# A change to a kernel

A Trainium2 kernel in raw Bass. Each change is traced through the code before it is run; then its result is given, and at the end why.

## The inputs

From the reference program:

~~~python
kernel_name = 'mk_adaln_ffn_d1_seqx_r4_1088e7'
~~~

The reference program's inputs, by name, type and shape:

~~~text
x: float32 [64, 64, 512]
itok_B_0_7: int32 [64]
L0_cond_weights: float32 [8, 64, 64]
L0_ffn_gate_w: float32 [8, 512]
L0_ffn_expert_fc1: float32 [8, 352, 512]
L0_ffn_expert_fc2: float32 [8, 352, 512]
L0_ffn_expert_proj: float32 [8, 512, 352]
L0_ffn_shared_fc1: float32 [1408, 512]
L0_ffn_shared_fc2: float32 [1408, 512]
L0_ffn_shared_proj: float32 [512, 1408]
L0_ffn_shared_gate_w: float32 [1, 512]
~~~

## The kernel

This version passes the check below. Parts that the changes do not touch are left out, as marked.

~~~python
from contextlib import ExitStack
import concourse.bass as bass
from concourse import mybir
ALU = mybir.AluOpType
ACT = mybir.ActivationFunctionType
AX_X = mybir.AxisListType.X
F32 = mybir.dt.float32
F32R = mybir.dt.float32r
BF16 = mybir.dt.bfloat16
I32 = mybir.dt.int32
U32 = mybir.dt.uint32
P = 128
# ... lines 13 to 16 left out
TILES = TOKENS // P
# ... lines 18 to 21 left out
KC = C // P
E = 8
F = 352
FCH = [(0, 128), (128, 128), (256, 96)]
FS = 1408
SCH = FS // P
# ... lines 28 to 33 stand in the diff
BT = 4
BLOCKS = TILES // BT
BN = BT * P
TS = 256
HALVES = 2 * TOKENS // P + E - 1
WHOLE = 2 * TOKENS // TS
SINGLE = HALVES - 2 * WHOLE
XT = WHOLE + SINGLE
GROUPS = SINGLE - 1
TAIL = 2 + 4 * GROUPS + 2
KEYS = []
for _n in range(XT):
# ... lines 46 to 52 left out
CHOICES = 2 * TILES
# ... lines 54 to 62 left out
PREP = TILES - 3 * LATE
FORM_OF = {P1: 0, P2: 1, P4: 2, P6: 3, P7: 4, P5: 5, P3: 6}
GRP = 8
THR = TOKENS // TS
# ... lines 67 to 69 left out
for _name, _n in (("ident", P), ("before", P), ("rev", E * TILES), ("col", P), ("pidx", 1),
                  ("choice_tile", CHOICES), ("thr", THR), ("key", XT), ("single_key", XT)):
# ... lines 72 to 74 left out
def build_program(nc, x, subj, cond_w, gates, ew12, ewp, sw12, swp, consts, out):
# ... lines 76 to 84 left out
    with ctx:
        def sb(name, shape, dt):
            return ctx.enter_context(nc.sbuf_tensor(name, shape, dt))
        def sem(name):
            return ctx.enter_context(nc.semaphore(name))
# ... lines 90 to 109 left out
        w12_hi = sb("w12_hi", [P, SHARED_MOST * UP], F32R)
        w12_lo = sb("w12_lo", [P, SHARED_MOST * UP], F32R)
# ... lines 112 to 115 left out
        raw12 = sb("raw12", [P, 2 * E_UP], F32)
# ... lines 117 to 122 left out
        g_sb = sb("g_sb", [P, 2 * BN], F32)
        h_sb = sb("h_sb", [P, 2 * BN], F32)
# ... lines 125 to 133 left out
        ex_x_hi, ex_x_lo = ex_x
# ... lines 135 to 160 left out
        raw_up = [r[:, 0:UP].rearrange("p (k h f) -> p k h f", k=KC, h=2) for r in (raw12, rawp)]
        w_sums = raw12[:, UP:2 * UP].rearrange("p (q k f) -> p q k f", q=4, k=2)
        w_forms = raw12[:, 2 * UP:2 * UP + PRODUCTS * SLOT].rearrange("p (q s k f) -> p s q k f", q=PRODUCTS, s=2, k=2)
# ... lines 164 to 166 left out
        def temp(*shape, dt=F32, parts=P):
# ... lines 168 to 171 left out
            a = raw12[0:parts, free_at[0]:free_at[0] + words]
            free_at[0] += words
            assert free_at[0] <= 2 * E_UP
# ... lines 175 to 180 left out
        small = temp(8, TILES)
        cmp_thr = temp(E, THR)
        percnt = temp(15, E)
        cmp_tile = temp(XT, E - 1, parts=1)
        te_f = temp(XT, parts=1)
        single_f = temp(XT, parts=1)
# ... lines 187 to 194 left out
        is_lane = pick_bf[:, 0:2 * GRP * P].rearrange("p (u g n) -> p u g n", u=2, g=GRP)
        is_half = pick_bf[:, 2 * GRP * P:GRP * (2 * P + HALVES)].rearrange("p (g n) -> p g n", g=GRP)
        def const(name, parts=P):
# ... lines 198 to 203 stand in the diff
        late_bank = bank_o + bank_h[3:]
        lead_bank = bank_t + bank_o
        consts_in = sem("consts_in")
# ... lines 207 to 245 left out
        class Ffn:
            def __init__(self, n):
                self.raw_loaded = [sem(f"{n}_raw{i}") for i in range(6)]
                self.w_hi = sem(f"{n}_w_hi")
                self.w_lo = sem(f"{n}_w_lo")
# ... lines 251 to 254 left out
                self.g_ready = sem(f"{n}_g_ready")
                self.h_mul = sem(f"{n}_h_mul")
                self.h_hi = sem(f"{n}_h_hi")
                self.h_lo = sem(f"{n}_h_lo")
                self.o_full = sem(f"{n}_o_full")
                self.o_kept = sem(f"{n}_o_kept")
# ... lines 261 to 266 stand in the diff
        y_stored = [sem("y_stored0"), sem("y_stored1")]
        picked_in = [sem(f"picked_in{u}") for u in range(4)]
        pick_half = sem("pick_half")
# ... lines 270 to 309 left out
        def all_y_stored(eng):
            for u in range(2):
                eng.wait_ge(y_stored[u], 16 * ((XT + 1 - u) // 2))
        def shared_pieces(n, q):
# ... lines 314 to 327 stand in the diff
            def front_load(t, u):
                sp.dma_start(x_tiles[:, u, :], x_rows[bass.ds(t * P, P), :]).then_inc(fx_loaded[u], 16)
            def front_store(t, u):
# ... lines 331 to 354 left out
            def load_raw(n, q):
                f, ch = shared[n], PARTS[n][q]
                if q:
                    sp.dma_start(raw12[:, q * UP:(q + 1) * UP], sw12[ch]).then_inc(f.raw_loaded[q], 16)
# ... lines 359 to 416 left out
            def load_expert(i, u):
                e = sp.value_load(tile_expert[0:1, bass.ds(i, 1)], min_val=0, max_val=E - 1)
                sp.dma_start(raw12[:, u * E_UP:(u + 1) * E_UP], ew12[bass.ds(e, 1), :, :].rearrange("e p n -> (e p) n")
# ... lines 420 to 423 left out
                sp.dma_start(rawp[0:FCH[2][1], u * E_DOWN + 2 * C:(u + 1) * E_DOWN], w[2 * P:F, :]).then_inc(ex.raw_loaded[u], 16)
            sp.wait_ge(routing_done, 1)
            sp.wait_ge(shared[0].w_lo, 2 * len(PARTS[0]))
# ... lines 427 to 438 left out
            def load_late_wp(g):
                at = (g + 1) % TEAMS * TEAM * C
                for part, w in enumerate((wp_hi, wp_lo)):
                    sp.dma_start(w[:, at:at + TEAM * C].bitcast(F32), late_down[:, part, g * TEAM * C:(g + 1) * TEAM * C]
# ... lines 443 to 452 left out
                sp.dma_start(half_rows(out_rows, b, t), res_halves[t]).then_inc(late.res_out[t], 16)
            def store_whole(i, q, u):
                sp.wait_ge(ex.o_kept, 2 * (i + 1))
# ... lines 456 to 462 stand in the diff
                store_whole(i, q, u)
            def single_and_whole(i, g, q):
# ... lines 465 to 476 left out
            with sp.Fori(0, (XT - 7 - TAIL) // 2) as it:
# ... lines 478 to 480 left out
            for i in range(XT - 7, XT - 2):
                whole_step(i, i - SINGLE, i % 2)
                if i in (XT - 6, XT - 5):
                    load_late_x(0, i - XT + 6)
# ... lines 485 to 487 left out
            store_whole(XT - 2, XT - 2 - SINGLE, 1)
            sp.wait_ge(late.down_stored, 16 * LATE)
            load_late_wp(0)
            sp.wait_ge(ex.h_full, 3 * XT)
            for p in (P5, P2, P4, P3):
                load_late_w(0, p)
            store_whole(XT - 1, XT - 1 - SINGLE, 0)
            for b in range(HBLOCKS):
                for j in range(LATE):
                    n = b * LATE + j
# ... lines 498 to 504 stand in the diff
                        else:
                            load_late_res(b, 1)
# ... lines 507 to 527 left out
        def _(pool):
# ... lines 529 to 543 left out
            nc.gpsimd.tensor_tensor(maps_lo[:, :, :], maps[:, :, :], maps_hi[:, :, :], ALU.subtract).then_inc(maps_split, 1)
# ... lines 545 to 548 left out
            def late_sums(j):
# ... lines 550 to 554 left out
                nc.gpsimd.tensor_tensor(s1, a21, a22, ALU.add).then_inc(late.summed, 1)
                nc.gpsimd.tensor_tensor(s3, a11, a21, ALU.subtract).then_inc(late.summed, 1)
                pool.wait_ge(late.summed, sums + 1)
                nc.gpsimd.tensor_tensor(s2, s1, a11, ALU.subtract).then_inc(late.summed, 1)
                pool.wait_ge(late.summed, sums + 3)
                nc.gpsimd.tensor_tensor(s4, a12, s2, ALU.subtract).then_inc(late.summed, 1)
                nc.gpsimd.dma_start(down_raw, swp[PARTS[1][j]]).then_inc(late.down_in, 16)
            def late_split(hi, lo, source, n):
                nc.gpsimd.tensor_copy(hi, source).then_inc(late.split_hi, 1)
                pool.wait_ge(late.split_hi, n + 1)
                nc.gpsimd.tensor_tensor(lo, source, hi, ALU.subtract).then_inc(late.split_lo, 1)
# ... lines 566 to 571 left out
            def late_split_raw(j):
# ... lines 573 to 575 left out
                nc.gpsimd.dma_start(late_up[j], raw12[:, 2 * UP:2 * UP + PRODUCTS * SLOT]).then_inc(late.up_stored, 16)
# ... lines 577 to 584 left out
            for t in range(LEAD, TILES):
                j, part = divmod(t - PREP - 1, 3)
# ... lines 587 to 596 left out
                j, part = divmod(t - PREP, 3)
                pool.wait_ge(blk_ready, 4 * (t - LEAD + 1))
                if t == PREP - 1:
                    pool.wait_ge(shared[0].w_lo, 2 * len(PARTS[0]))
# ... lines 601 to 640 left out
            pool.wait_ge(ex.rows_loaded[0], 32 * ((XT + 1) // 2) - 16 * SINGLE)
            pool.wait_ge(ex.t_done, 2 * XT)
            pool.wait_ge(ex.h_lo, 3 * XT)
# ... lines 644 to 649 left out
        def _(pe):
            def front_map(t, k, bank):
# ... lines 652 to 654 left out
                pe.matmul(bank[:, :], wblk[:, k % 4, :], x_tiles[:, k % 4, :], start=True, stop=True).then_inc(cond_done, 1)
# ... lines 656 to 702 left out
            def product(dst, stat, moving, first, last, small=None):
                (sh, sl), (mh, ml) = stat, moving
                for i, (a, m) in enumerate(((sh, mh), (sh, ml), (sl, mh))):
                    mm = pe.matmul(dst, a, m, start=(first and i == 0), stop=(last and i == 2))
                    if small:
                        small(i)
                return mm
            def first_chunk():
                f = shared[0]
                pe.wait_ge(frow_ready, LEAD)
                pe.wait_ge(f.w_lo, 1)
# ... lines 714 to 731 left out
            def shared_stage1(n, b, between=None, front=0):
# ... lines 733 to 738 left out
                for j in range(1 if first and n == 0 else 0, chunks):
                    if isinstance(b, int) and b == 0:
                        pe.wait_ge(f.w_lo, 2 * j + 1)
# ... lines 742 to 761 left out
            def shared_row(n, b, r, front=0):
# ... lines 763 to 766 left out
                for j in range(chunks):
                    if r == 0:
                        pe.wait_ge(f.h_lo, b * chunks + j + 1)
                        if isinstance(b, int) and b == 0:
                            pe.wait_ge(f.w_lo, 2 * j + 2)
# ... lines 772 to 777 left out
                    if front and r < 3 and j >= 1:
                        if r == 0 and j == 1:
                            pe.wait_ge(f.h_mul, b * chunks + chunks - 1)
# ... lines 781 to 815 left out
            for r in range(BT):
                if r == 2:
                    pe.wait_ge(routing_done, 1)
                    pe.wait_ge(ex.rows_loaded[0], 32)
                    for k in range(2):
# ... lines 821 to 843 stand in the diff
                for ks in ((0, 1), (2,)):
                    pe.wait_ge(ex.h_lo, 3 * i + ks[-1] + 1)
                    for r in range(2):
                        c = slice(r * P, (r + 1) * P)
                        for k in ks:
                            fn = FCH[k][1]
                            w = slice(u * E_DOWN + k * C, u * E_DOWN + (k + 1) * C)
                            def small(pas, at=3 * (2 * r + k)):
                                q = at + pas
                                if ks != (2,) and q < row_tiles * KC:
                                    transpose_rows(ex, 2 * (i + 1), q // KC, rows[:, 2 * (1 - u) + q // KC, :], (q % KC,),
                                                   3 - row_tiles)
                            m = product(bank_o[r][:, :], (h_hi[0:fn, k, c], h_lo[0:fn, k, c]),
                                        (wp_hi[0:fn, w], wp_lo[0:fn, w]), k == 0, k == 2, small)
                        if ks == (2,):
                            m.then_inc(ex.o_full, 1)
            def whole_step(i, u, loaded, row_tiles=2):
                expert_stage1(i, u)
                pe.wait_ge(ex.rows_loaded[1 - u], loaded)
# ... lines 863 to 878 stand in the diff
                for j, (f0, fn) in enumerate(FCH):
# ... lines 880 to 886 stand in the diff
                    w = slice(j * C, (j + 1) * C)
                    m = product(bank_o[0][:, :], (h_hi[0:fn, 3 + j, 0:P], h_lo[0:fn, 3 + j, 0:P]),
                                (wp_hi[0:fn, w], wp_lo[0:fn, w]), j == 0, j == 2)
                m.then_inc(ex.o_full, 2)
            def single_and_whole(i, g, loaded, loaded_next):
                pe.wait_ge(ex.rows_loaded[1], loaded)
# ... lines 893 to 899 stand in the diff
                        if k == KC - 1:
                            m.then_inc(ex.h_full, 1)
                    if k == 0:
# ... lines 903 to 915 left out
            with pe.Fori(0, (XT - 1 - TAIL) // 2) as it:
                whole_step(TAIL + 2 * it, 0, 32 * it + 16 * TAIL + 32)
                whole_step(TAIL + 1 + 2 * it, 1, 32 * it + before + 64)
            expert_stage1(XT - 1, 0)
            expert_stage2(XT - 1, 0, 0)
            def late_product(n, p, bank, first):
# ... lines 922 to 924 left out
                halves = [w_slot[p][:, part * 2 * P:(part + 1) * 2 * P].rearrange("p (k f) -> p k f", k=2) for part in range(2)]
                x2 = [form(part, p).rearrange("p (k t) -> p k t", k=2) for part in range(2)]
                for k in range(2):
                    for i, (w, x) in enumerate(((0, 0), (0, 1), (1, 0))):
                        m = pe.matmul(bank[:, :], halves[w][:, k, :], x2[x][:, k, :], start=(first and k == 0 and i == 0),
                                      stop=(k == 1 and i == 2), skip_group_check=not first)
                m.then_inc(late.p_full, 1)
            def late_chunk(n):
                bank_a, bank_b, bank_d, bank_c, bank_e = *bank_t, *bank_h[0:3]
                if n == 0:
                    pe.wait_ge(ex.x_lo, 2 * XT)
                    pe.wait_ge(ex.h_mul, 3 * XT)
# ... lines 937 to 970 left out
            for b in range(HBLOCKS):
                for g in range(TEAMS):
                    for jj in range(TEAM):
                        late_chunk(b * LATE + g * TEAM + jj)
                    if b == 0:
                        pe.wait_ge(late.wp_in[g], 32)
                        if g == 0:
                            pe.wait_ge(ex.o_kept, 2 * XT)
                    late_rows(b, g)
        @block.scalar
        def _(act):
            copy = lambda o, i: nc.scalar.activation(o, i, ACT.Copy)
            def front_rows(t, k, bank, stores):
# ... lines 984 to 987 left out
                copy(rows[:, k % 4, :], bank[:, :]).then_inc(frow_ready, 1)
            def split_fx(t, k, loads):
                act.wait_ge(fx_loaded[k % 4], 16 * loads)
                copy(fx_hi_at[k % 2], x_tiles[:, k % 4, :]).then_inc(fx_hi, 1)
# ... lines 992 to 1004 left out
            def split_shared(n, q, part=(0, 1)):
                act.wait_ge(shared[n].raw_loaded[q], 32)
                pieces = list(shared_pieces(n, q))
                for k in part:
                    raw, hi, _ = pieces[k]
                    copy(hi, raw).then_inc(shared[n].w_hi, 1)
            def gates(n, b, ahead=0, front=0):
                f, chunks = shared[n], len(PARTS[n])
                for j in range(chunks):
# ... lines 1014 to 1016 left out
                    nc.scalar.activation(g_sb[:, (j % 2) * BN:(j % 2 + 1) * BN], bank_h[2 * (j % 2)][:, :], ACT.Silu
                                         ).then_inc(f.g_ready, 1)
# ... lines 1019 to 1035 left out
            def routing_exps():
                act.wait_ge(shifted, 1)
                nc.scalar.activation(tmp[:, :, :], tmp[:, :, :], ACT.Exp).then_inc(exps, 1)
                nc.scalar.activation(small[:, 2, :], small[:, 2, :], ACT.Exp).then_inc(exps, 1)
            def lead_split(t):
                act.wait_ge(ft_done, t + 1)
                copy(x_hi[:, :, t * P:(t + 1) * P], lead_bank[t][:, :].rearrange("p (k t) -> p k t", k=KC)
                     ).then_inc(lead_hi, 1)
            nc.scalar.dma_start(raw12[:, 0:UP], sw12[PARTS[0][0]]).then_inc(first_raw, 16)
            front_rows(0, 0, bank_h[0], 0)
            for t in range(1, LEAD):
                front_rows(t, t, bank_h[t], 0)
# ... lines 1048 to 1050 left out
            copy(wp_hi[:, 0:C], rawp[:, 0:C]).then_inc(shared[0].w_hi, 1)
# ... lines 1052 to 1059 left out
            with act.Fori(FULL + 2, BLOCKS - 1) as b:
                shared_step(0, b, gate=False)
            gates(0, BLOCKS - 1)
            def split_w(i, u, part):
                pieces = list(expert_pieces(u))
                for k in part:
                    raw, hi, _ = pieces[k]
                    copy(hi, raw).then_inc(ex.w_hi, 1)
# ... lines 1068 to 1070 left out
            def keep_y(i, u, stores):
                for r in range(2):
# ... lines 1073 to 1075 left out
                    elif r == 0:
                        act.wait_ge(res_stored, 16 * BLOCKS)
                    copy(res[:, 2 * u + r, :], bank_o[r][:, :]).then_inc(ex.o_kept, 1)
# ... lines 1079 to 1085 stand in the diff
                        expert_gate(i, j)
                    if j == 0:
                        w_waits(i + 1, 1 - u, it + 1 + u)
                    split_w(i + 1, 1 - u, (2 * j, 2 * j + 1))
                    if not gate_first:
                        expert_gate(i, j)
                if row_tiles == 1:
                    act.wait_ge(ex.t_done, 2 * (i + 2))
                    copy(one_x_hi[:, :, :], bank_t[0][:, :].rearrange("p (k t) -> p k t", k=KC)).then_inc(ex.x_hi, 2)
# ... lines 1095 to 1097 left out
                split_w(i + 1, 1 - u, (6,))
                keep_y(i, u, it)
            def single_and_whole(i, g, it):
                w_waits(i + 1, 1, it + 1)
                split_w(i + 1, 1, (0, 1))
                for r in range(2):
                    split_x(ex, 2 * (i + 1), r)
                act.wait_ge(ex.h_full, 3 * i + 1)
                nc.scalar.activation(g_sb[:, 0:F], bank_h[3][:, 0:F], ACT.Silu).then_inc(ex.g_ready, 3)
                split_w(i + 1, 1, range(2, PIECES))
                act.wait_ge(single_turned, g + 1)
                for j in (slice(0, 2), slice(2, 3)):
                    fn = FCH[j.start][1]
                    copy(h_hi[0:fn, 3 + j.start:3 + j.stop, 0:P],
                         bank_h[3][0:fn, j.start * P:j.stop * P].rearrange("p (j t) -> p j t", t=P)
# ... lines 1113 to 1117 left out
                copy(res[:, 0, :], bank_o[0][:, :]).then_inc(ex.o_kept, 2)
                w_waits(i + 2, 0, it + 2)
                split_w(i + 2, 0, (0, 1))
                expert_gate(i + 1, 2)
                split_w(i + 2, 0, (2, 3))
                for r in range(2):
                    split_x(ex, 2 * (i + 2), r)
                split_w(i + 2, 0, range(KC, PIECES))
                keep_y(i + 1, 1, it)
            w_waits(0, 0, 1)
            split_w(0, 0, range(KC))
# ... lines 1129 to 1131 left out
            split_w(0, 0, range(KC, PIECES))
            whole_step(0, 0, 0, True)
            whole_step(1, 1, 0, row_tiles=1)
            with act.Fori(0, GROUPS) as g:
                single_and_whole(2 + 4 * g, g, 2 * g + 1)
                whole_step(4 + 4 * g, 0, 2 * g + 2)
                whole_step(5 + 4 * g, 1, 2 * g + 2, row_tiles=1)
            single_and_whole(TAIL - 2, GROUPS, TAIL // 2 - 1)
            with act.Fori(TAIL // 2, (XT - 1) // 2) as it:
# ... lines 1141 to 1157 left out
            def late_chunk(n):
# ... lines 1159 to 1161 left out
                copy(p1_sb, bank_t[0][:, :]).then_inc(late.p1_kept, 1)
# ... lines 1163 to 1168 left out
                nc.scalar.activation(g1_sb, bank_t[0][:, :], ACT.Silu).then_inc(late.g1, 1)
                next_weights(n, (P5, P2))
                act.wait_ge(late.h1, n + 1)
                copy(late_h[0][:, jj, 0:BN], h1_sb).then_inc(late.h_hi, 1)
                act.wait_ge(late.c12, n + 1)
                nc.scalar.activation(g2_sb, g2_sb, ACT.Silu).then_inc(late.g2, 1)
                next_weights(n, (P4,))
                act.wait_ge(late.h2, n + 1)
                copy(late_h[0][:, jj, BN:HB], h2_sb).then_inc(late.h_hi, 1)
                next_weights(n, (P3,))
            act.wait_ge(ex.o_full, 2 * (XT - 1))
# ... lines 1180 to 1194 left out
        def _(dve):
# ... lines 1196 to 1245 left out
            def route_second():
                top(rest[:, :, :], small[:, 1, :], top2)
                nc.vector.tensor_tensor(both_bf[:, :, :], top1[:, :, :], top2[:, :, :], ALU.add).then_inc(both_ready, 1)
                nc.vector.tensor_tensor(small[:, 2, :], small[:, 1, :], small[:, 0, :], ALU.subtract)
                nc.vector.tensor_tensor(tmp[:, :, :], lg, spread(small[:, 0, :]), ALU.subtract).then_inc(shifted, 1)
# ... lines 1251 to 1287 left out
            def tile_experts():
                for key, starts, count in (("key", first, te_f), ("single_key", odd_first, single_f)):
                    link(nc.vector.tensor_tensor(cmp_tile[:, :, :], const(key, 1).unsqueeze(2).to_broadcast([1, XT, E - 1]),
                                                 starts[0:1, 1:E].unsqueeze(1).to_broadcast([1, XT, E - 1]), ALU.is_ge))
                    link(nc.vector.tensor_reduce(count, cmp_tile[:, :, :], AX_X, ALU.add))
                link(nc.vector.tensor_scalar(single_f, single_f, float(E - 1), None, ALU.subtract))
                link(nc.vector.tensor_tensor(cmp_tile[:, :, 0], const("key", 1), upto[0:1, E - 1:E].to_broadcast([1, XT]), ALU.is_ge))
                link(nc.vector.tensor_tensor(single_f, single_f, cmp_tile[:, :, 0], ALU.mult))
                link(nc.vector.tensor_tensor(te_f, te_f, single_f, ALU.add))
                link(nc.vector.tensor_copy(tile_expert[:, :], te_f))
            def choice_slots():
                link(nc.vector.tensor_tensor(scan[:, :, :], scan[:, :, :], total[:, :, :], ALU.subtract))
                link(nc.vector.tensor_tensor(flat(total), flat(rest), flat(scan), ALU.add))
                link(nc.vector.tensor_tensor(total, total, by_expert(prev), ALU.subtract))
                link(nc.vector.tensor_tensor(tmp, total, by_expert(limit), ALU.is_ge))
                link(nc.vector.tensor_tensor(tmp, tmp, by_expert(jump), ALU.mult))
                link(nc.vector.tensor_tensor(total, total, by_expert(base), ALU.add))
                link(nc.vector.tensor_tensor(total, total, tmp, ALU.add))
                for k, mask in enumerate((top1, top2)):
                    link(nc.vector.tensor_tensor(tmp[:, :, :], mask[:, :, :], total[:, :, :], ALU.mult))
                    link(nc.vector.tensor_reduce(posf[:, k * TILES:(k + 1) * TILES], over_e(tmp[:, :, :]), AX_X, ALU.add))
# ... lines 1309 to 1315 left out
            def choice_ids(g):
# ... lines 1317 to 1322 left out
                nc.vector.tensor_scalar(ids_bf[g % 2][:, :, 0, :], is_half, const("pidx"), None, ALU.mult)
                nc.vector.tensor_tensor(ids_bf[g % 2][:, :, 1, :], is_half,
                                        ctile_bf[:, c].unsqueeze(2).to_broadcast([P, GRP, HALVES]), ALU.mult
                                        ).then_inc(ids_ready, 1)
            def slot_tokens():
                dve.wait_ge(ids_used, CHOICES // GRP)
                link(nc.vector.tensor_copy(tok_f[:, :], bank_t[0][:, 0:HALVES]))
                link(nc.vector.scalar_tensor_tensor(out=tok_f[:, :], in0=bank_t[0][:, HALVES:2 * HALVES], scalar=float(P),
                                                    in1=tok_f[:, :], op0=ALU.mult, op1=ALU.add))
                nc.vector.tensor_copy(token_of[:, :], tok_f[:, :]).then_inc(routing_done, 1)
            def hidden(f, n, j, fn, width, bank2, tok):
                g = slice(tok * width, (tok + 1) * width)
                dve.wait_ge(f.g_ready, n + 1)
                nc.vector.tensor_tensor(h_sb[0:fn, g], bank2, g_sb[0:fn, g], ALU.mult).then_inc(f.h_mul, 1)
                dve.wait_ge(f.h_mul, n + 1)
                nc.vector.tensor_copy(h_hi[0:fn, j, 0:width], h_sb[0:fn, g]).then_inc(f.h_hi, 1)
                dve.wait_ge(f.h_hi, n + 1)
                nc.vector.tensor_tensor(h_lo[0:fn, j, 0:width], h_sb[0:fn, g], h_hi[0:fn, j, 0:width], ALU.subtract
                                        ).then_inc(f.h_lo, 1)
            def rest_x(f, n, r):
                dve.wait_ge(f.x_hi, n + 1)
                c = slice(r * P, (r + 1) * P)
                nc.vector.tensor_tensor(ex_x_lo[:, :, c], bank_t[r % 2][:, :].rearrange("p (k t) -> p k t", k=KC),
                                        ex_x_hi[:, :, c], ALU.subtract).then_inc(f.x_lo, 1)
            def split_shared(n, q, part=(0, 1)):
                pieces = list(shared_pieces(n, q))
                for k in part:
                    raw, hi, lo = pieces[k]
                    dve.wait_ge(shared[n].w_hi, 2 * q + k + n)
                    nc.vector.tensor_tensor(lo, raw, hi, ALU.subtract).then_inc(shared[n].w_lo, 1)
            def rest_xt(n, b):
                dve.wait_ge(shared[n].x_hi, x_count(n, b))
                nc.vector.tensor_tensor(x_lo[:, :, :].rearrange("p k (r t) -> p r k t", r=BT),
                                        xt_in[:, :, :].rearrange("p r (k t) -> p r k t", k=KC),
                                        x_hi[:, :, :].rearrange("p k (r t) -> p r k t", r=BT), ALU.subtract
                                        ).then_inc(shared[n].x_lo, 1)
            def hiddens(n, b, ahead=0, between=None, front=0):
                f, chunks = shared[n], len(PARTS[n])
                for j in range(chunks):
# ... lines 1362 to 1365 left out
                    hidden(f, b * chunks + j, j, P, BN, bank_h[2 * (j % 2) + 1][:, :], j % 2)
                    if between:
                        between(j)
            def row_sum(n, b, r):
                f, t = shared[n], b * BT + r
                dve.wait_ge(f.o_full, t + 1)
                nc.vector.scalar_tensor_tensor(out=res[:, r, :], in0=bank_o[r % 2][:, :], scalar=s_gate[:, bass.ds(t, 1)],
                                               in1=res[:, r, :], op0=ALU.mult, op1=ALU.add).then_inc(f.o_kept, 1)
# ... lines 1374 to 1392 left out
            raw, hi, lo = next(shared_pieces(0, 0))
            nc.vector.tensor_copy(hi, raw).then_inc(first_w_hi, 1)
            dve.wait_ge(first_w_hi, 1)
            nc.vector.tensor_tensor(lo, raw, hi, ALU.subtract).then_inc(shared[0].w_lo, 1)
            for t0 in range(0, LEAD, 2):
                for t in (t0, t0 + 1):
                    dve.wait_ge(lead_hi, t + 1)
                    c = slice(t * P, (t + 1) * P)
                    nc.vector.tensor_tensor(x_lo[:, :, c], lead_bank[t][:, :].rearrange("p (k t) -> p k t", k=KC),
                                            x_hi[:, :, c], ALU.subtract).then_inc(lead_lo, 1)
# ... lines 1403 to 1406 left out
            for t in range(2):
                front_logits(t, bank_h[2 + t])
# ... lines 1409 to 1420 left out
            nc.vector.tensor_copy(before_bf[:, :], const("before"))
# ... lines 1422 to 1430 left out
            shared_tail(0, FULL + 2)
            choice_ids(2)
            hiddens(0, FULL + 3, between=lambda j: choice_ids(j + 3) if j < 4 else None)
# ... lines 1434 to 1453 stand in the diff
                    dve.wait_ge(ex.x_hi, 2 * (i + 2))
                    nc.vector.tensor_tensor(one_x_lo[:, :, :], bank_t[0][:, :].rearrange("p (k t) -> p k t", k=KC),
                                            one_x_hi[:, :, :], ALU.subtract).then_inc(ex.x_lo, 2)
# ... lines 1457 to 1459 left out
                split_w(i + 1, 1 - u, (6,))
            def single_and_whole(i):
                split_w(i + 1, 1, (0,))
                for r in range(2):
                    rest_x(ex, 2 * (i + 1) + r, r)
# ... lines 1465 to 1471 stand in the diff
                    fn = FCH[j.start][1]
                    nc.vector.tensor_tensor(h_lo[0:fn, 3 + j.start:3 + j.stop, 0:P],
                                            bank_h[3][0:fn, j.start * P:j.stop * P].rearrange("p (j t) -> p j t", t=P),
                                            h_hi[0:fn, 3 + j.start:3 + j.stop, 0:P], ALU.subtract
                                            ).then_inc(ex.h_lo, 2 - j.start // 2)
                split_w(i + 1, 1, range(KC, PIECES))
                for j in range(2):
                    expert_hidden(i + 1, j)
                split_w(i + 2, 0, (0, 1))
                expert_hidden(i + 1, 2)
                split_w(i + 2, 0, (2, 3))
                for r in range(2):
                    rest_x(ex, 2 * (i + 2) + r, r)
                split_w(i + 2, 0, range(KC, PIECES))
            dve.wait_ge(res_loaded, 16 * BLOCKS)
            for r in range(BT):
                split_w(0, 0, (r,))
# ... lines 1489 to 1491 left out
            split_w(0, 0, range(KC, PIECES))
            whole_step(0, 0, True)
            whole_step(1, 1, row_tiles=1)
            with dve.Fori(0, GROUPS) as g:
                single_and_whole(2 + 4 * g)
                whole_step(4 + 4 * g, 0)
                whole_step(5 + 4 * g, 1, row_tiles=1)
            single_and_whole(TAIL - 2)
            with dve.Fori(TAIL // 2, (XT - 1) // 2 - 2) as it:
                for u in range(2):
                    whole_step(2 * it + u, u)
            def late_sum(b, q):
                out, a, c, op = ((x_t3, x22, x12, ALU.subtract), (x_t1, x12, x11, ALU.subtract),
                                 (x_t2, x22, x_t1, ALU.subtract), (x_t4, x_t2, x21, ALU.subtract))[q]
# ... lines 1506 to 1515 left out
            def late_x_lo(b, p):
                dve.wait_ge(late.x_hi, PRODUCTS * b + p + 1)
                hi, lo = (form(part, p).rearrange("p (k r t) -> p r k t", k=2, r=BT) for part in range(2))
                nc.vector.tensor_tensor(lo, x_source[p].rearrange("p r (k t) -> p r k t", k=2), hi, ALU.subtract
                                        ).then_inc(late.x_lo, 1)
            def late_pick(t):
# ... lines 1522 to 1525 left out
                for k, done in enumerate((pick_half, picked_used)):
                    nc.vector.scalar_tensor_tensor(out=late_res(r), in0=picks[t % RING][:, k, :], scalar=p_top[:, k, t:t + 1],
                                                   in1=late_res(r), op0=ALU.mult, op1=ALU.add).then_inc(done, 1)
                    dve.wait_ge(done, t + 1)
            def late_c12(n):
                dve.wait_ge(late.p_full, PRODUCTS * n + P3 + 1)
                nc.vector.tensor_tensor(g2_sb, bank_h[1][:, :], u2_sb, ALU.add).then_inc(late.c12, 1)
            def late_chunk(n):
# ... lines 1534 to 1536 left out
                nc.vector.tensor_tensor(u2_sb, bank_t[1][:, :], p1_sb, ALU.add).then_inc(late.u2, 1)
                dve.wait_ge(late.p_full, at + P7)
                dve.wait_ge(late.u2, n + 1)
                nc.vector.tensor_tensor(u3_sb, bank_h[0][:, :], u2_sb, ALU.add).then_inc(late.u3, 1)
                dve.wait_ge(late.p_full, at + P5)
                dve.wait_ge(late.u3, n + 1)
                nc.vector.tensor_tensor(h2_sb, bank_h[1][:, :], u3_sb, ALU.add).then_inc(late.c22, 1)
                dve.wait_ge(late.p_full, at + P4)
                nc.vector.tensor_tensor(h1_sb, u3_sb, bank_h[2][:, :], ALU.subtract).then_inc(late.c21, 1)
                dve.wait_ge(late.g1, n + 1)
                dve.wait_ge(late.c21, n + 1)
                nc.vector.tensor_tensor(h1_sb, h1_sb, g1_sb, ALU.mult).then_inc(late.h1, 1)
# ... lines 1549 to 1551 left out
                nc.vector.tensor_tensor(late_h[1][:, jj, 0:BN], h1_sb, late_h[0][:, jj, 0:BN], ALU.subtract).then_inc(late.h_lo, 1)
# ... lines 1553 to 1556 left out
                nc.vector.tensor_tensor(h2_sb, h2_sb, g2_sb, ALU.mult).then_inc(late.h2, 1)
# ... lines 1558 to 1560 left out
                nc.vector.tensor_tensor(late_h[1][:, jj, BN:HB], h2_sb, late_h[0][:, jj, BN:HB], ALU.subtract).then_inc(late.h_lo, 1)
            def late_row(b, g, r):
# ... lines 1563 to 1568 left out
                nc.vector.scalar_tensor_tensor(out=late_res(r), in0=late_bank[row % 3][:, :], scalar=s_gate[:, t:t + 1],
                                               in1=late_res(r), op0=ALU.mult, op1=ALU.add).then_inc(late.o_kept, 1)
# ... lines 1571 to 1606 left out
def constants():
    import numpy as np
    c = {
        "ident": np.eye(P),
        "before": np.triu(np.ones((P, P)), 1),
        "rev": np.tile(np.repeat(E - np.arange(E), TILES), (P, 1)),
        "col": np.tile(np.arange(P), (P, 1)),
        "pidx": np.arange(P)[:, None],
        "choice_tile": np.tile(np.arange(CHOICES) % TILES, (P, 1)),
        "thr": np.tile(np.arange(THR) * TS, (P, 1)),
        "key": np.tile(np.array(KEYS), (P, 1)),
        "single_key": np.tile(HALVES - 1 - np.array(KEYS), (P, 1)),
    }
    return np.ascontiguousarray(np.concatenate([c[k] for k in CONST], axis=1).astype(np.float32))
def kernel(x, itok_B_0_7, L0_cond_weights, L0_ffn_gate_w, L0_ffn_expert_fc1, L0_ffn_expert_fc2, L0_ffn_expert_proj,
           L0_ffn_shared_fc1, L0_ffn_shared_fc2, L0_ffn_shared_proj, L0_ffn_shared_gate_w):
    import numpy as np
    import concourse.bacc as bacc
# ... lines 1625 to 1631 stand in the diff
        "subj": np.asarray(itok_B_0_7).reshape(1, BATCH),
        "cond_w": np.asarray(L0_cond_weights),
        "gates": gates.T.reshape(KC, P, E + 1).transpose(1, 0, 2),
        "ew12": up.transpose(0, 2, 1).reshape(E, KC, P, 2 * F).transpose(0, 2, 1, 3).reshape(E, P, KC * 2 * F),
        "ewp": np.asarray(L0_ffn_expert_proj).transpose(0, 2, 1),
        "sw12": sup.transpose(0, 3, 1, 2).reshape(SCH, KC, P, 2 * P).transpose(0, 2, 1, 3).reshape(SCH, P, KC * 2 * P),
        "swp": np.asarray(L0_ffn_shared_proj).T.reshape(SCH, P, C),
# ... lines 1639 to 1642 left out
    for name, a in arrays.items():
        a = np.ascontiguousarray(a)
# ... lines 1645 to 1650 left out
~~~

## The check

Each version is built for the chip and then run in the instruction-level simulator with its race detector on. The run must end, and the outputs must be finite and agree with the reference within bounds. A version can fail by a data race, a semaphore race, a deadlock, NaN or inf, wrong values, a read of memory that it has not written, or a refusal by the build. The simulator fills memory that was never written with NaN and refuses most reads of bytes that still belong to an earlier tile. The race detector takes semaphore waits and drains, with what follows from them, as order. Queue order serves between TensorE's matmuls and transposes, except in the row-tile case below; on another engine it does not order a compute instruction's write after an earlier compute instruction's read, whatever the distance. It also counts as data races, when nothing orders them, two engines on one PSUM bank and 32-partition quadrant, reads included; two matmuls from different row tiles of one tiling mode into one bank and quadrant; and two Pool instructions in which different Q7 cores both read or both write the same 16 partitions, the cores being counted from each operand's start partition. A wait on an engine's compute instruction covers its earlier compute instructions. Most reads of SBUF or PSUM bytes last written under another tensor's name are refused, padding included.

## Change 1, to the kernel above

~~~diff
--- before.py
+++ after.py
@@ -28,6 +28,10 @@
 UP = KC * 2 * P
 E_UP = KC * 2 * F
 E_DOWN = len(FCH) * C
+FOLD = 64
+E_HI = 2 * F + FOLD
+UP_AT = F + FCH[2][1] - FOLD
+FOLD_AT = 2 * F - FOLD
 SHARED_MOST = 6
 PARTS = [list(range(0, 5)), list(range(5, 11))]
 EARLY = 2
@@ -198,6 +202,7 @@
             a, n = CONST[name]
             return cst[0:parts, a:a + n]
         ident = const("ident")
+        u_sb = h_sb[:, 3 * TS:4 * TS]
         bank_t = [ctx.enter_context(nc.psum_tensor(f"bank_t{i}", [P, 512], F32)) for i in range(2)]
         bank_o = [ctx.enter_context(nc.psum_tensor(f"bank_o{i}", [P, 512], F32)) for i in range(2)]
         bank_h = [ctx.enter_context(nc.psum_tensor(f"bank_h{i}", [P, 512], F32)) for i in range(4)]
@@ -261,6 +266,7 @@
         shared = [Ffn("s0")]
         ex = Ffn("ex")
         ex.t_done = sem("ex_t_done")
+        ex.u_ready = sem("ex_u_ready")
         single_turned = sem("single_turned")
         res_loaded = sem("res_loaded")
         res_stored = sem("res_stored")
@@ -314,14 +320,21 @@
             up, down = slice(q * UP, (q + 1) * UP), slice(q * C, (q + 1) * C)
             yield raw12[:, up], w12_hi[:, up], w12_lo[:, up]
             yield rawp[:, down], wp_hi[:, down], wp_lo[:, down]
+        def expert_up(u, k):
+            return u * E_UP + k * 2 * F, (u * KC + k) * E_HI
         def expert_pieces(u):
             for k in range(KC):
-                a = u * E_UP + k * 2 * F
-                yield raw12[:, a:a + 2 * F], w12_hi[:, a:a + 2 * F], w12_lo[:, a:a + 2 * F]
+                a, b = expert_up(u, k)
+                yield raw12[:, a:a + 2 * F], w12_hi[:, b:b + 2 * F], w12_lo[:, a:a + 2 * F]
             for k, (_, n) in enumerate(FCH):
                 a = u * E_DOWN + k * C
                 yield rawp[0:n, a:a + 512], wp_hi[0:n, a:a + 512], wp_lo[0:n, a:a + 512]
         PIECES = KC + len(FCH)
+        RESTS = PIECES + 1
+        def folded_piece(u):
+            raw = raw12[:, u * E_UP:(u + 1) * E_UP].rearrange("p (k f) -> p k f", k=KC)
+            hi = w12_hi[:, u * KC * E_HI:(u + 1) * KC * E_HI].rearrange("p (k f) -> p k f", k=KC)
+            return raw[:, :, FOLD_AT:2 * F], hi[:, :, FOLD_AT:2 * F], hi[:, :, 2 * F:E_HI]
         block = ctx.enter_context(nc.Block())
         @block.sync
         def _(sp):
@@ -456,7 +469,7 @@
                 sp.dma_start(slot_dram[bass.ds(q * TS, TS), :].rearrange("(r p) c -> p r c", p=P),
                              res[:, 2 * u:2 * u + 2, :]).then_inc(y_stored[u], 16)
             def next_load(i, u):
-                sp.wait_ge(ex.w_lo, PIECES * (i + 1))
+                sp.wait_ge(ex.w_lo, RESTS * (i + 1))
                 load_expert(i + 2, u)
             def whole_step(i, q, u):
                 next_load(i, u)
@@ -498,7 +511,7 @@
                     if j == 0:
                         sp.wait_ge(late.p_full, PRODUCTS * (n + 1))
                         if b == 0:
-                            sp.wait_ge(ex.w_lo, PIECES * XT)
+                            sp.wait_ge(ex.w_lo, RESTS * XT)
                             sp.wait_ge(res_stored, 16 * BLOCKS)
                             all_y_stored(sp)
                             load_late_res(0, 0)
@@ -821,23 +834,31 @@
                         transpose_rows(ex, 0, k, rows[:, k, :])
                 shared_row(0, BLOCKS - 1, r)
             def up_product(i, u, j, h, k, start, stop):
-                f0, fn = FCH[j]
-                a = u * E_UP + k * 2 * F + h * F + f0
-                return product(bank_h[j][0:fn, h * TS:(h + 1) * TS], (w12_hi[:, a:a + fn], w12_lo[:, a:a + fn]),
+                lo, hi = expert_up(u, k)
+                bank = bank_h[j][:, h * TS:(h + 1) * TS]
+                if (j, h) == (2, 1):
+                    for part, x in enumerate((ex_x_hi, ex_x_lo)):
+                        m = pe.matmul(bank, w12_hi[:, hi + FOLD_AT:hi + E_HI], x[:, k, :], start=(start and part == 0),
+                                      stop=(stop and part == 1))
+                    return m
+                f = FCH[j][0] + h * UP_AT
+                return product(bank, (w12_hi[:, hi + f:hi + f + P], w12_lo[:, lo + f:lo + f + P]),
                                (ex_x_hi[:, k, :], ex_x_lo[:, k, :]), start, stop)
             def whole_chunk(i, u, j):
                 at_least(pe, ex.h_mul, 3 * (i - 1) + j + 1)
+                if j == 2:
+                    pe.wait_ge(ex.w_lo, RESTS * i + KC + 1)
                 for h in range(2):
                     for k in range(KC):
                         m = up_product(i, u, j, h, k, k == 0, k == KC - 1)
                 m.then_inc(ex.h_full, 1)
             def expert_stage1(i, u):
                 pe.wait_ge(ex.x_lo, 2 * (i + 1))
-                pe.wait_ge(ex.w_lo, PIECES * i + KC)
+                pe.wait_ge(ex.w_lo, RESTS * i + KC)
                 for j in range(3):
                     whole_chunk(i, u, j)
             def expert_stage2(i, u, row_tiles):
-                pe.wait_ge(ex.w_lo, PIECES * (i + 1))
+                pe.wait_ge(ex.w_lo, RESTS * (i + 1))
                 if isinstance(i, int) and i == 0:
                     pe.wait_ge(shared[0].o_kept, TILES)
                 at_least(pe, ex.o_kept, 2 * i)
@@ -863,16 +884,16 @@
                 expert_stage2(i, u, row_tiles)
             def single_up(i):
                 pe.wait_ge(ex.x_lo, 2 * (i + 1))
-                pe.wait_ge(ex.w_lo, PIECES * i + KC)
+                pe.wait_ge(ex.w_lo, RESTS * i + KC + 1)
                 for h in range(2):
                     for k in range(KC):
-                        a = k * 2 * F + h * F
+                        lo, hi = (a + h * F for a in expert_up(0, k))
                         def small(pas, at=3 * k):
                             q = at + pas
                             if h == 0 and q < 2 * KC:
                                 transpose_rows(ex, 2 * (i + 1), q // KC, rows[:, 2 + q // KC, :], (q % KC,))
                         m = product(bank_h[3 - h][:, 0:F], (one_x_hi[:, k, :], one_x_lo[:, k, :]),
-                                    (w12_hi[:, a:a + F], w12_lo[:, a:a + F]), k == 0, k == KC - 1, small)
+                                    (w12_hi[:, hi:hi + F], w12_lo[:, lo:lo + F]), k == 0, k == KC - 1, small)
                     m.then_inc(ex.h_full, 1 + h)
             def single_transpose(i, g):
                 pe.wait_ge(ex.h_mul, 3 * (i + 1))
@@ -880,7 +901,7 @@
                     m = pe.transpose(bank_h[3][0:fn, j * P:(j + 1) * P], h_sb[:, f0:f0 + fn], ident)
                 m.then_inc(single_turned, 1)
             def single_down(i):
-                pe.wait_ge(ex.w_lo, PIECES * (i + 1))
+                pe.wait_ge(ex.w_lo, RESTS * (i + 1))
                 pe.wait_ge(ex.o_kept, 2 * i)
                 pe.wait_ge(ex.h_lo, 3 * (i + 1))
                 for j, (_, fn) in enumerate(FCH):
@@ -893,7 +914,7 @@
                 single_up(i)
                 pe.wait_ge(ex.x_lo, 2 * (i + 2))
                 for k in range(KC):
-                    pe.wait_ge(ex.w_lo, PIECES * (i + 1) + k + 1)
+                    pe.wait_ge(ex.w_lo, RESTS * (i + 1) + k + 1)
                     for j in range(2):
                         for h in range(2):
                             m = up_product(i + 1, 1, j, h, k, k == 0 and h == 0, k == KC - 1 and h == 1)
@@ -1079,7 +1100,12 @@
             def expert_gate(i, j):
                 fn = FCH[j][1]
                 act.wait_ge(ex.h_full, 3 * i + j + 1)
-                nc.scalar.activation(g_sb[0:fn, j * TS:(j + 1) * TS], bank_h[j][0:fn, 0:TS], ACT.Silu).then_inc(ex.g_ready, 1)
+                if j == 2:
+                    copy(u_sb[0:FOLD, :], bank_h[2][FOLD:P, TS:2 * TS])
+                gate = nc.scalar.activation(g_sb[0:fn, j * TS:(j + 1) * TS], bank_h[j][0:fn, 0:TS], ACT.Silu)
+                if j == 2:
+                    gate = copy(u_sb[FOLD:fn, :], bank_h[2][fn:P, 0:TS])
+                gate.then_inc(ex.g_ready, 1)
             def whole_step(i, u, it, gate_first=False, row_tiles=2):
                 for j in range(3):
                     if gate_first:
@@ -1434,20 +1460,31 @@
             shared_tail(0, FULL + 3)
             choice_ids(7)
             hiddens(0, BLOCKS - 1, between=steps_of({0: slot_tokens}))
-            def split_w(i, u, part):
+            def split_w(i, u, part, single=False):
                 pieces = list(expert_pieces(u))
                 for k in part:
                     raw, hi, lo = pieces[k]
                     dve.wait_ge(ex.w_hi, PIECES * i + k + 1)
-                    nc.vector.tensor_tensor(lo, raw, hi, ALU.subtract).then_inc(ex.w_lo, 1)
+                    if k < KC and not single:
+                        raw, hi, lo = (a[:, 0:FOLD_AT] for a in (raw, hi, lo))
+                    nc.vector.tensor_tensor(lo, raw, hi, ALU.subtract).then_inc(ex.w_lo, 2 if single and k == KC - 1 else 1)
+                    if k == KC - 1 and not single:
+                        raw, hi, lo = folded_piece(u)
+                        nc.vector.tensor_tensor(lo, raw, hi, ALU.subtract).then_inc(ex.w_lo, 1)
             def expert_hidden(i, j):
                 fn = FCH[j][1]
-                hidden(ex, 3 * i + j, j, fn, TS, bank_h[j][0:fn, TS:2 * TS], j)
+                up = bank_h[j][:, TS:2 * TS]
+                if j == 2:
+                    dve.wait_ge(ex.g_ready, 3 * i + 3)
+                    nc.vector.tensor_tensor(u_sb[0:FOLD, :], up[0:FOLD, :], u_sb[0:FOLD, :], ALU.add).then_inc(ex.u_ready, 1)
+                    dve.wait_ge(ex.u_ready, i + 1)
+                    up = u_sb[0:fn, :]
+                hidden(ex, 3 * i + j, j, fn, TS, up, j)
             def whole_step(i, u, hidden_first=False, row_tiles=2):
                 for j in range(3):
                     if hidden_first:
                         expert_hidden(i, j)
-                    split_w(i + 1, 1 - u, (2 * j, 2 * j + 1))
+                    split_w(i + 1, 1 - u, (2 * j, 2 * j + 1), row_tiles == 1)
                     if not hidden_first:
                         expert_hidden(i, j)
                 if row_tiles == 1:
@@ -1465,7 +1502,11 @@
                 split_w(i + 1, 1, (1,))
                 dve.wait_ge(ex.g_ready, 3 * (i + 1))
                 dve.wait_ge(ex.h_full, 3 * (i + 1))
-                nc.vector.tensor_tensor(h_sb[:, 0:F], bank_h[2][:, 0:F], g_sb[:, 0:F], ALU.mult).then_inc(ex.h_mul, 3)
+                back = UP_AT - F
+                nc.vector.tensor_tensor(h_sb[:, F - back:F], bank_h[2][:, 0:back], g_sb[:, F - back:F], ALU.mult
+                                        ).then_inc(ex.u_ready, 1)
+                nc.vector.tensor_tensor(h_sb[:, 0:F - back], bank_h[2][:, back:F], g_sb[:, 0:F - back], ALU.mult
+                                        ).then_inc(ex.h_mul, 3)
                 split_w(i + 1, 1, (2, 3))
                 dve.wait_ge(ex.h_hi, 3 * (i + 1))
                 for j in (slice(0, 2), slice(2, 3)):
@@ -1625,7 +1666,8 @@
     from concourse import mybir as mb
     from concourse.bass_utils import run_bass_kernel_spmd
     gates = np.concatenate([np.asarray(L0_ffn_gate_w), np.asarray(L0_ffn_shared_gate_w)], axis=0)
-    up = np.concatenate([np.asarray(L0_ffn_expert_fc1), np.asarray(L0_ffn_expert_fc2)], axis=1)
+    fc2 = np.asarray(L0_ffn_expert_fc2)
+    up = np.concatenate([np.asarray(L0_ffn_expert_fc1), fc2[:, F + F - UP_AT:], fc2[:, :F + F - UP_AT]], axis=1)
     sup = np.stack([np.asarray(L0_ffn_shared_fc1).reshape(SCH, P, C), np.asarray(L0_ffn_shared_fc2).reshape(SCH, P, C)], 1)
     arrays = {
         "x": np.asarray(x),
~~~

### Trace

1. Hunks in order.
 - Constants: FOLD=64, E_HI=768, UP_AT=384, FOLD_AT=640.
 - `u_sb` is columns 768:1024 of `h_sb`. `ex.u_ready` is a new semaphore.
 - `expert_up` gives `w12_hi` a pitch of 768 per k, while `raw12` and `w12_lo` keep 704. `RESTS` is 8, and `folded_piece` gives 3-D views.
 - SP waits on `w_lo` use RESTS.
 - PE: `up_product`, `whole_chunk`, both stages, the single functions and their `w_lo` waits.
 - ACT: `expert_gate` adds two copies for j=2.
 - DVE: `split_w`, `expert_hidden`, and the single multiply cut in two.
 - Host: the columns of fc2 are rotated.

2. Does `w12_hi` hold the wider layout? The pieces of width 512 over FCH and `split_w(…, (6,))` give C=512, KC=4, PIECES=7. The tensor has 6*4*256 = 6144 columns. The last expert slice ends at (1*4+3)*768+768 = 6144, an exact fit. `raw12` and `w12_lo` offsets do not move. Buffer 0 of the high part now ends at 3072 instead of 2816, and buffer 1 spans 3072:6144. The placement of `w_slot` and other aliases is in left-out lines, so nothing can be concluded about an alias there.

3. Are the columns the right features? The host packs gate at 0:352, up 320..351 at 352:384, and up 0..319 at 384:704.
 - j=0: h=0 takes 0:128; h=1 takes 384:512, up 0..127.
 - j=1: 128:256 and 512:640, up 128..255.
 - j=2, h=0: 256:384, gate 256..351 in rows 0..95 and up 320..351 in rows 96..127.
 - j=2, h=1: high columns 640:768. Rows 0..63 are up 256..319 from the high weights, rows 64..127 the same features from the low weights.

 Over x_hi and x_lo this sums hi·x_hi, hi·x_lo, lo·x_hi and a harmless lo·x_lo. Adding the halves gives up 256..319, and the other 32 come from rows 96..127. All 96 features are in order in `u_sb[0:96]`.

4. Do the `w_lo` counts add up? In a whole tile k=0..2 give 3, k=3 gives 1, the folded write gives 1, k=4..6 give 3: 8. In a single tile k=3 increments by 2, so 3+2+3 = 8. The flag `row_tiles == 1` is set in tile 1, whose next tile 2 is the first single, and in tile 5+4g, whose next is 6+4g, again a single; the last such leads to TAIL-2. In `single_and_whole` both i+1 and i+2 are whole and take the default. Tile 0 is split by `(r,)` for r=0..3, so its fold runs at r=3. No tile gets the wrong kind.

5. Does PE read before a write? Chunks 0 and 1 and gate 2 use low columns below 640, each written by the shortened subtract, under `RESTS * i + KC`. Chunk 2 waits `RESTS * i + KC + 1`, which the folded write meets. The fold reads `hi[:, :, FOLD_AT:2 * F]` for all four k after DVE waited `PIECES * i + k + 1` with k=3, so ACT's writes are in. `single_up` waits count 5, reached only at the increment by 2, when the full 704 low columns stand. In the interleaved loop only j=0,1 run, at `RESTS * (i + 1) + k + 1`. The chunk-2 call for that tile is in left-out lines, though `whole_chunk` carries its own wait.

6. Can the fold overwrite bytes PE still reads? Columns 704:768 of a buffer were read by chunk 2 of an earlier whole tile. DVE's fold follows `w_hi` of the new tile, so it inherits whatever held ACT's overwrite of the same buffer. The body of `w_waits` is left out; however, ACT's own overwrite of 640:704, read by the very same matmuls, needs that order too. The fold adds no weaker path.

7. Is SP's reload of `raw12` ordered after the fold's extra read? `next_load` waits `RESTS * (i + 1)`, which includes that instruction.

8. ACT side of j=2. After `h_full >= 3i+3`, it copies bank_h[2] rows 64..127 to `u_sb[0:64]`, runs Silu, copies rows 96..127 to `u_sb[64:96]`, then increments `g_ready`. Starts of 64, 0, 96 and 64 are quadrant starts, with 64 or 32 partitions that stay inside the memory. Sources are fp32 PSUM, the destination SBUF; the Trainium skill's PSUM page lets ScalarE read there. PE now writes all 128 rows of both halves, so no unwritten row is read. The wait on the last copy covers the other two.

9. Do ACT and DVE meet on bank_h[2]? `dve.wait_ge(ex.g_ready, 3 * i + 3)` stands before the add, so ACT has finished. The add has one PSUM input, within the PSUM page's limit of one. It is followed by `dve.wait_ge(ex.u_ready, i + 1)`, which orders the read of `u_sb` after the write. `h_mul` then covers the add, and PE's next write of bank 2 waits `3 * (i - 1) + j + 1` at j=2, which is 3(i+1) for the next tile.

10. Is the next write of `u_sb` ordered after the last read? ACT at tile i waits `h_full` 3i+3; PE reached it after `h_mul >= 3i`, the multiply of tile i-1. With a single between, `h_mul` counts 3 more and covers earlier DVE work. For tile 0, shared use of `h_sb` lies before DVE's `split_w(0, …)`, whose `w_lo` gates PE's first expert chunk. Every path passes through that increment. Late aliases of `h_sb` are not printed.

11. Does `u_ready` keep pace? Each whole tile adds 1, and the single's first multiply adds 1, so after tile i the count is i+1. All increments come from DVE, in order, so none stands in for another.

12. The single multiply: bank_h[2] column 0:32 holds up 320..351 and 32:352 holds up 0..319. `back` is 32; `h_sb[320:352]` takes the first and `h_sb[0:320]` the second, each against its gate columns. Only the second bears `h_mul` by 3, and it follows the first. Reads of `h_sb` by tile i-1's low split ended before `expert_stage2(i-1)`, which waits `h_lo`, and PE's `h_full` for the single comes after that.

13. Accumulation flags. For j=2, h=0 closes before h=1 starts; the second start clears bits but no data, as the PSUM page says, so the gate half survives. In the interleaved loop h=1 starts without the flag onto cleared bits and overwrites, untouched by j=2. Row tiles remain full 128.

14. Weighing. No printed line gives a fault. The riskiest new access is the ACT write of `u_sb` over the DVE read of the previous tile; it is closed by `at_least(pe, ex.h_mul, 3 * (i - 1) + j + 1)` followed by ACT's wait on `h_full`. What remains is unseen aliasing of `w12_hi` beyond 2816 and of the `h_sb` tail. The forecast is that the version passes.

Verdict before the run: it passes the check (chance of passing: 80 in 100).

### Result

The version passed the check. It also gave the right result on a Trainium2 chip.

## Why change 1 passed

A near version failed with a data race:

~~~text
PsumBankConflict: PSUM bank conflict (core 0): DVE READ(bank_h2) and the earlier Activation READ(bank_h2) both use PSUM bank 6, partitions 0-31, and nothing orders them: the earlier instruction is Activation instruction #145 and engine DVE is only synchronized with Activation instructions through #144.
Prior Instruction I-8698 : ACT Activation out=[dt.float32@g_sb_set+512:[[1024, 96], [1, 256]]] in=[dt.float32@bank_h2_set:[[512, 96], [1, 256]], 0, 1, 0] func=ActivationFunctionType.Silu 
[cut]
~~~

From that version to this one (the hunks that bear on the fault; 3 others are left out):

~~~diff
--- before.py
+++ after.py
@@ -1102,5 +1102,5 @@
                 act.wait_ge(ex.h_full, 3 * i + j + 1)
                 if j == 2:
-                    copy(u_sb[0:FOLD, :], bank_h[2][FOLD:P, TS:2 * TS]).then_inc(ex.g_ready, 1)
+                    copy(u_sb[0:FOLD, :], bank_h[2][FOLD:P, TS:2 * TS])
                 gate = nc.scalar.activation(g_sb[0:fn, j * TS:(j + 1) * TS], bank_h[j][0:fn, 0:TS], ACT.Silu)
                 if j == 2:
@@ -1476,9 +1476,9 @@
                 up = bank_h[j][:, TS:2 * TS]
                 if j == 2:
-                    dve.wait_ge(ex.g_ready, 4 * i + 3)
+                    dve.wait_ge(ex.g_ready, 3 * i + 3)
                     nc.vector.tensor_tensor(u_sb[0:FOLD, :], up[0:FOLD, :], u_sb[0:FOLD, :], ALU.add).then_inc(ex.u_ready, 1)
                     dve.wait_ge(ex.u_ready, i + 1)
                     up = u_sb[0:fn, :]
-                hidden(ex, 3 * i + j, j, fn, TS, up, j, 4 * i + j + 1 + (j == 2))
+                hidden(ex, 3 * i + j, j, fn, TS, up, j)
             def whole_step(i, u, hidden_first=False, row_tiles=2):
                 for j in range(3):
~~~

The easiest place to break is `bank_h[2]` in a whole tile at j = 2. ScalarE reads it three times: rows 64 to 127 for the first copy, rows 0 to 95 for the Silu, rows 96 to 127 for the last copy. VectorE then reads rows 0 to 63 in the new add. The rule comes from the check and from the Trainium skill's PSUM page: two engines may not access one bank and 32-partition quadrant together, even when both only read.

Here the first copy increments nothing, and `gate.then_inc(ex.g_ready, 1)` sits on the last copy. A whole tile raises `g_ready` by 3, so `dve.wait_ge(ex.g_ready, 3 * i + 3)` before the add is met only by the last copy, which covers the earlier two.

In the near version the first copy also raised `g_ready`, making 4 per tile, and the add waited for `4 * i + 3`. Gates 0 and 1 give 4i + 2, so the first copy met that wait while the Silu was still unordered. The message agrees: the earlier read is a Silu over 96 partitions of `bank_h2`, Activation #145, and VectorE is synchronized only through #144, likely that copy. The VectorE read is likely the add; the printed text does not show it.

The trace in hindsight. Step 9 decided it: the `g_ready` wait stands before the add, and step 8 had put the increment on the last copy and noted that it covers the other two. That is the order the near version lacked. Step 14 ranked the overwrite of `u_sb` as riskiest, while the near version broke at the bank. Step 9 follows bank 2 only into a whole tile; before a single, `expert_stage2` waits on `h_lo`, which covers the add. Steps 2, 5, 6 and 10 rested in part on left-out lines (aliases, the chunk-2 call, `w_waits`). The pass shows no fault there in the simulator, and the chip run gave the right result.

To carry over. When a change adds reads of one PSUM bank on ScalarE and VectorE, check that the wait before the second engine's read covers the first engine's last read of a shared quadrant, for example by an increment on that read or on a later compute instruction of that engine, and recount the semaphore per tile.
